# A change to a kernel

A Trainium2 kernel in Tile. Each change is traced through the code before it is run; then its result is given, and at the end why.

## The inputs

The reference program's inputs, by name, type and shape:

~~~text
x: float32 [8, 512, 512]
ctx_2048: float32 [8, 64, 512]
mask_BxS2_bk0: bool [8, 64]
L0_ffn_w1: float32 [2048, 512]
L0_ffn_g1: float32 [512]
L0_ffn_w2: float32 [2048, 512]
L0_ffn_g2: float32 [512]
L0_ffn_w3: float32 [512, 2048]
L0_ffn_g3: float32 [2048]
~~~

## The kernel

This version passes the check below. Lines that stand in the diff are not repeated here, as marked.

~~~python
# ... lines 1 to 3 stand in the diff
from concourse import mybir
from concourse._compat import with_exitstack
from concourse.masks import make_identity
# ... lines 7 to 23 stand in the diff
    tc: tile.TileContext,
    x: bass.AP,
    mem: bass.AP,
    mask: bass.AP,
    w1: bass.AP,
    g1: bass.AP,
    w2: bass.AP,
    g2: bass.AP,
    w3: bass.AP,
    g3: bass.AP,
    out: bass.AP,
):
    nc = tc.nc
    B, S, D = x.shape
    M = mem.shape[1]
    H = w1.shape[0]
    NC = S // P
# ... lines 41 to 356 stand in the diff
]
_OUTS = [((8, 512, 512), "float32")]
def kernel(**inputs):
    import numpy as _np
    import concourse.bacc as _bacc
    import concourse.tile as _tile
    from concourse import mybir as _mybir
    from concourse.bass_utils import run_bass_kernel_spmd as _run
    nc = _bacc.Bacc("TRN2", target_bir_lowering=False, num_devices=1)
    arrays, args = {}, []
    for name in _INS:
        a = _np.ascontiguousarray(inputs[name])
        arrays[f"in_{name}_dram"] = a
        args.append(nc.dram_tensor(f"in_{name}_dram", a.shape, _mybir.dt.from_np(a.dtype), kind="ExternalInput").ap())
    for i, (shape, dtype) in enumerate(_OUTS):
        dt = _mybir.dt.from_np(_np.dtype(dtype))
        args.append(nc.dram_tensor(f"out_{i}_dram", shape, dt, kind="ExternalOutput").ap())
    with _tile.TileContext(nc) as tc:
        kernel_body(tc, *args)
    r = _run(nc, [arrays], core_ids=[0])
    return r.results[0]["out_0_dram"]
~~~

## The check

Each version is built for the chip and then run in the instruction-level simulator with its race detector on. The run must end, and the outputs must be finite and agree with the reference within bounds. A version can fail by a data race, a semaphore race, a deadlock, NaN or inf, wrong values, a read of memory that it has not written, or a refusal by the build. The simulator fills memory that was never written with NaN and refuses most reads of bytes that still belong to an earlier tile. Tile gives a tile its slot at its first write; tiles of one tag take their slots in the order in which the code first writes them, while other ready work may be reordered; a deadlock over slots is found when the kernel is built.

## Change 1, to the kernel above

~~~diff
--- before.py
+++ after.py
@@ -1,3 +1,4 @@
+from collections import deque
 from contextlib import ExitStack
 import concourse.bass as bass
 import concourse.tile as tile
@@ -7,17 +8,17 @@
 F32 = mybir.dt.float32
 F16 = mybir.dt.float16
 BF16 = mybir.dt.bfloat16
+I32 = mybir.dt.int32
 U8 = mybir.dt.uint8
 AF = mybir.ActivationFunctionType
 ALU = mybir.AluOpType
 AX = mybir.AxisListType
 P = 128
-OFFSET = 1536.0
-MAGIC = float(2**23 + 0x6600)
 ROUND = float(3 * 2**22)
 LN_EPS = 1e-5
 EPS = 1e-8
 NEG = -1e30
+LN2 = 0.6931471805599453
 @with_exitstack
 def kernel_body(
     ctx: ExitStack,
@@ -41,316 +42,463 @@
     ND = D // P
     NH = H // P
     HC = 512
-    NHC = H // HC
+    HW = 1024
+    NW = H // HW
+    NK = 4
     const = ctx.enter_context(tc.tile_pool(name="const", bufs=1))
     wpool = ctx.enter_context(tc.tile_pool(name="wq", bufs=1))
-    xpool = ctx.enter_context(tc.tile_pool(name="x", bufs=B))
+    big = ctx.enter_context(tc.tile_pool(name="big", bufs=8))
     small = ctx.enter_context(tc.tile_pool(name="small", bufs=4))
-    ps_mm = ctx.enter_context(tc.tile_pool(name="ps_mm", bufs=4, space=bass.MemoryType.PSUM))
-    ps_tr = ctx.enter_context(tc.tile_pool(name="ps_tr", bufs=2, space=bass.MemoryType.PSUM))
-    ps_o = ctx.enter_context(tc.tile_pool(name="ps_o", bufs=2, space=bass.MemoryType.PSUM))
+    fp = ctx.enter_context(tc.tile_pool(name="fp", bufs=2))
+    att = ctx.enter_context(tc.tile_pool(name="att", bufs=2))
+    ps_mm = ctx.enter_context(tc.tile_pool(name="ps_mm", bufs=3, space=bass.MemoryType.PSUM))
+    ps_o = ctx.enter_context(tc.tile_pool(name="ps_o", bufs=1, space=bass.MemoryType.PSUM))
+    ps_a = ctx.enter_context(tc.tile_pool(name="ps_a", bufs=1, space=bass.MemoryType.PSUM))
+    def bcast(ap, shape):
+        return ap.rearrange("p (n o) -> p n o", o=1).broadcast_to(shape)
     ident = const.tile([P, P], F32, name="ident")
     make_identity(nc, ident)
-    ident_h = const.tile([P, P], F16, name="ident_h")
-    nc.vector.tensor_copy(ident_h, ident)
     ident_b = const.tile([P, P], BF16, name="ident_b")
     nc.vector.tensor_copy(ident_b, ident)
     mean_w = const.tile([P, P], F32, name="mean_w")
     nc.vector.memset(mean_w, 1.0 / (H * D))
+    ones = const.tile([2, P], F32, name="ones")
+    nc.vector.memset(ones, 1.0)
     neg_half = const.tile([P, NC], F32, name="neg_half")
     nc.vector.memset(neg_half, -0.5)
-    mask_u8 = const.tile([P, B, M], U8, name="mask_u8")
-    nc.gpsimd.dma_start(
-        mask_u8.rearrange("p b m -> p (b m)"),
-        mask.rearrange("b m -> (b m)").partition_broadcast(P),
-    )
-    keep = const.tile([P, B, M], F32, name="keep")
-    nc.vector.tensor_copy(keep, mask_u8)
+    round_c = const.tile([P, 1], F32, name="round_c")
+    nc.vector.memset(round_c, ROUND)
+    alpha = const.tile([P, 3], F32, name="alpha")
     mask_bias = const.tile([P, B, M], F32, name="mask_bias")
-    nc.vector.tensor_scalar(mask_bias, keep, -NEG, NEG, ALU.mult, ALU.add)
     valid = const.tile([P, B], F32, name="valid")
-    nc.vector.tensor_reduce(valid, keep, AX.X, ALU.max)
+    g_bc = const.tile([P, 2, D], F32, name="g_bc")
+    g3_bc = const.tile([P, H], F32, name="g3_bc")
     w1T = wpool.tile([P, ND, H], BF16, name="w1T")
     w2T = wpool.tile([P, ND, H], BF16, name="w2T")
     w3T = wpool.tile([P, NH, D], BF16, name="w3T")
-    w_mean = const.tile([P, 3], F32, name="w_mean")
-    alpha = const.tile([P, 3], F32, name="alpha")
-    xs = []
+    def masks():
+        mask_u8 = const.tile([P, B, M], U8, name="mask_u8")
+        nc.gpsimd.dma_start(
+            mask_u8.rearrange("p b m -> p (b m)"),
+            mask.rearrange("b m -> (b m)").partition_broadcast(P),
+        )
+        keep = att.tile([P, D], F32, tag="t", name="keep")
+        keep = keep.rearrange("p (b m) -> p b m", m=M)
+        nc.vector.tensor_copy(keep, mask_u8)
+        nc.vector.tensor_scalar(mask_bias, keep, -NEG, NEG, ALU.mult, ALU.add)
+        nc.vector.tensor_reduce(valid, keep, AX.X, ALU.max)
     def rsqrt(dst, src, n):
         nc.gpsimd.tensor_tensor(dst, src, neg_half[:, :n], ALU.pow)
-    with (
-        tc.tile_pool(name="raw", bufs=5) as rawp,
-        tc.tile_pool(name="att", bufs=2) as attp,
-        tc.tile_pool(name="att3", bufs=3) as att3,
-    ):
-        def load_x(b):
-            xt = xpool.tile([P, NC, D], F32, tag="x", name=f"x_{b}")
-            nc.gpsimd.dma_start(xt, x[b].rearrange("(p c) d -> p c d", c=NC))
-            mt = attp.tile([M, D], F32, tag="mem", name=f"mem_{b}", bufs=3)
-            nc.gpsimd.dma_start(mt, mem[b])
-            xs.append(xt)
-            return mt
-        def scores(b, mt):
-            xt = xs[b]
-            mTp = ps_tr.tile([P, ND, M], F32, tag="tr", name=f"mTp_{b}")
+    raw = {}
+    def load_w(i):
+        w = (w1, w2, w3)[i]
+        raw[i] = []
+        for k in range(NK):
+            t = big.tile([P, H], F32, tag="big", name=f"raw_{i}_{k}")
+            if i < 2:
+                rows = w[k * (H // NK) : (k + 1) * (H // NK), :]
+                nc.sync.dma_start(
+                    t.rearrange("p (j d) -> p j d", d=D), rows.rearrange("(j p) d -> p j d", p=P)
+                )
+            else:
+                nc.sync.dma_start(t, w[k * P : (k + 1) * P, :])
+            raw[i].append(t)
+    def quantise_w(i):
+        part = small.tile([P, NK], F32, tag="part", name=f"part_{i}")
+        for k in range(NK):
+            if k % 2:
+                nc.vector.tensor_reduce(
+                    part[:, k : k + 1], raw[i][k], AX.X, ALU.add, apply_absolute_value=True
+                )
+            else:
+                size = fp.tile([P, H], BF16, tag="hT", name=f"size_{i}_{k}", bufs=3)
+                nc.scalar.activation(size, raw[i][k], AF.Abs, accum_out=part[:, k : k + 1])
+            yield
+        tot = small.tile([P, 1], F32, tag="tot", name=f"tot_{i}")
+        nc.vector.tensor_reduce(tot, part, AX.X, ALU.add)
+        pm = ps_a.tile([P, 1], F32, tag="a", name=f"pm_{i}")
+        nc.tensor.matmul(pm, mean_w, tot, start=True, stop=True)
+        s = small.tile([P, 1], F32, tag="w_mean", name=f"w_mean_{i}")
+        nc.vector.tensor_copy(s, pm)
+        inv = small.tile([P, 1], F32, tag="inv", name=f"inv_{i}")
+        nc.vector.tensor_scalar(inv, s, EPS, None, ALU.add)
+        nc.vector.reciprocal(inv, inv)
+        yield
+        for k in range(NK):
+            t = raw[i][k]
+            nc.scalar.activation(t, t, AF.Tanh, scale=inv)
+            q = fp.tile([P, H], BF16, tag="hT", name=f"tq_{i}_{k}", bufs=3)
+            nc.vector.tensor_scalar(q, t, ROUND, -ROUND, ALU.add, ALU.add)
+            if i < 2:
+                pt = ps_mm.tile([P, ND, NK, P], BF16, tag="mm", name=f"pw_{i}_{k}")
+                for d in range(ND):
+                    for j in range(NK):
+                        at = j * D + d * P
+                        nc.tensor.transpose(pt[:, d, j, :], q[:, at : at + P], ident_b)
+                wT = (w1T, w2T)[i]
+                nc.vector.tensor_copy(
+                    wT[:, :, k * HC : (k + 1) * HC], pt.rearrange("p d j h -> p d (j h)")
+                )
+            else:
+                nc.sync.dma_start_transpose(w3T[:, :, k * P : (k + 1) * P], q)
+            if k == 0:
+                arctanh(i, s)
+            yield
+    def arctanh(i, s):
+        def t1(name, dt=F32):
+            return small.tile([P, 1], dt, tag="at_" + name, name=f"at_{name}_{i}", bufs=2)
+        den, y = t1("den"), t1("y")
+        nc.vector.tensor_scalar(den, s, -1.0, 1.0, ALU.mult, ALU.add)
+        rd = t1("rd")
+        nc.vector.reciprocal(rd, den)
+        nc.vector.scalar_tensor_tensor(y, s, 1.0, rd, ALU.add, ALU.mult)
+        ki, mi = t1("ki", I32), t1("mi", I32)
+        nc.vector.tensor_scalar(ki, y.bitcast(I32), 23, None, ALU.logical_shift_right)
+        nc.vector.tensor_scalar(
+            mi, y.bitcast(I32), 0x7FFFFF, 0x3F800000, ALU.bitwise_and, ALU.bitwise_or
+        )
+        kf = t1("kf")
+        nc.vector.tensor_copy(kf, ki)
+        nc.vector.tensor_scalar(kf, kf, -127.0, 0.5 * LN2, ALU.add, ALU.mult)
+        m = mi.bitcast(F32)
+        mp = t1("mp")
+        nc.vector.tensor_scalar(mp, m, 1.0, None, ALU.add)
+        nc.vector.reciprocal(mp, mp)
+        u = t1("u")
+        nc.vector.scalar_tensor_tensor(u, m, -1.0, mp, ALU.add, ALU.mult)
+        low, high = t1("low"), t1("high")
+        nc.vector.tensor_scalar(low, s, 0.25, None, ALU.is_lt)
+        nc.vector.tensor_scalar(high, s, 0.25, None, ALU.is_ge)
+        nc.vector.tensor_tensor(kf, kf, high, ALU.mult)
+        nc.vector.tensor_tensor(u, u, high, ALU.mult)
+        nc.vector.scalar_tensor_tensor(u, s, low, u, ALU.mult, ALU.add)
+        u2, ser = t1("u2"), t1("ser")
+        nc.vector.tensor_tensor(u2, u, u, ALU.mult)
+        nc.vector.tensor_scalar(ser, u2, 1.0 / 15, None, ALU.mult)
+        for n in (13, 11, 9, 7, 5, 3):
+            nc.vector.scalar_tensor_tensor(ser, ser, 1.0 / n, u2, ALU.add, ALU.mult)
+        nc.vector.scalar_tensor_tensor(ser, ser, 1.0, u, ALU.add, ALU.mult)
+        nc.vector.tensor_tensor(ser, ser, kf, ALU.add)
+        rt = t1("rt")
+        rsqrt(rt, den, 1)
+        nc.vector.scalar_tensor_tensor(ser, rt, 0.0, ser, ALU.mult, ALU.add)
+        nc.vector.tensor_scalar(alpha[:, i : i + 1], ser, 1.0 / 127, None, ALU.mult)
+    xs, mts = {}, {}
+    att_state = {}
+    def load_x(b):
+        mt = att.tile([P, D], F32, tag="mem", name=f"mem_{b}")
+        for half in range(2):
+            nc.sync.dma_start(mt[half * M : (half + 1) * M, :], mem[b])
+        mts[b] = mt
+        xt = big.tile([P, NC, D], F32, tag="big", name=f"x_{b}")
+        nc.sync.dma_start(xt, x[b].rearrange("(p c) d -> p c d", c=NC))
+        xs[b] = xt
+    def pre(b):
+        mt, xt = mts[b], xs[b]
+        amax = small.tile([P, 1], F32, tag="amax", name=f"amax_{b}")
+        nc.vector.tensor_reduce(amax, mt, AX.X, ALU.max, apply_absolute_value=True)
+        pr = ps_a.tile([1, P], F32, tag="a", name=f"pam_{b}")
+        nc.tensor.transpose(pr, amax, ident)
+        top = small.tile([1, 1], F32, tag="top", name=f"top_{b}")
+        nc.vector.tensor_reduce(top, pr, AX.X, ALU.max)
+        nc.vector.tensor_scalar(top, top, 2e-38, None, ALU.max)
+        nc.vector.tensor_scalar(
+            top.bitcast(I32), top.bitcast(I32), 0x7F800000, None, ALU.bitwise_and
+        )
+        pe = ps_a.tile([P, 1], F32, tag="a", name=f"pe_{b}")
+        nc.tensor.matmul(pe, ones[0:1, :], top, start=True, stop=True)
+        inv = small.tile([P, 1], F32, tag="minv", name=f"minv_{b}")
+        nc.vector.reciprocal(inv, pe)
+        scale = small.tile([P, 1], F32, tag="mscale", name=f"mscale_{b}")
+        nc.vector.tensor_scalar(scale, pe, float(D) ** -0.5, None, ALU.mult)
+        ve = small.tile([P, 1], F32, tag="ve", name=f"ve_{b}")
+        nc.vector.tensor_scalar(ve, pe, valid[:, b : b + 1], None, ALU.mult)
+        ms = att.tile([P, 2, D], F16, tag="ms", name=f"ms_{b}")
+        nc.scalar.activation(ms[:, 0, :], mt, AF.Copy, scale=inv)
+        nc.vector.scalar_tensor_tensor(ms[:, 1, :], mt, inv, ms[:, 0, :], ALU.mult, ALU.subtract)
+        mT = att.tile([P, 2 * ND, M], F16, tag="mT", name=f"mT_{b}")
+        nc.sync.dma_start_transpose(mT, ms[0:M, :, :].rearrange("p s d -> p (s d)"))
+        mT = mT.rearrange("p (s d) m -> p d s m", s=2)
+        yield
+        mv = small.tile([P, NC, 2], F32, tag="mv", name=f"mv_{b}")
+        for c in range(NC):
+            st = small.tile([P, 6], F32, tag="st", name=f"st_{b}_{c}")
+            nc.vector.bn_stats(st, xt[:, c, :])
+            nc.vector.bn_aggr(mv[:, c, :], st)
+            if c % 2:
+                yield
+        var = small.tile([P, NC], F32, tag="var", name=f"var_{b}")
+        nc.vector.tensor_scalar(var, mv[:, :, 1], LN_EPS, None, ALU.add)
+        rstd = small.tile([P, NC], F32, tag="rstd", name=f"rstd_{b}")
+        rsqrt(rstd, var, NC)
+        shift = small.tile([P, NC], F32, tag="shift", name=f"shift_{b}")
+        nc.vector.scalar_tensor_tensor(shift, mv[:, :, 0], -1.0, rstd, ALU.mult, ALU.mult)
+        psc = ps_a.tile([P, NC, 2, M], F32, tag="a", name=f"psc_{b}")
+        for c in range(NC):
+            t = att.tile([P, D], F32, tag="t", name=f"t_{b}_{c}")
+            nc.scalar.activation(
+                t, xt[:, c, :], AF.Identity, bias=shift[:, c : c + 1], scale=rstd[:, c : c + 1]
+            )
+            xh = att.tile([P, 2, D], F16, tag="xh", name=f"xh_{b}_{c}")
+            nc.scalar.copy(xh[:, 0, :], t)
+            nc.gpsimd.tensor_tensor(xh[:, 1, :], t, xh[:, 0, :], ALU.subtract)
+            xT = att.tile([P, 2 * ND, P], F16, tag="xT", name=f"xT_{b}_{c}")
+            nc.sync.dma_start_transpose(xT, xh.rearrange("p s d -> p (s d)"))
+            for n in range(2 * ND):
+                nc.tensor.matmul(
+                    psc[:, c, :, :].rearrange("p s m -> p (s m)"),
+                    xT[:, n, :],
+                    mT[:, n % ND, :, :],
+                    start=(n == 0),
+                    stop=(n == 2 * ND - 1),
+                )
+            yield
+        sc = att.tile([P, NC, M], F32, tag="sc", name=f"sc_{b}")
+        bias_b = mask_bias[:, b : b + 1, :].broadcast_to([P, NC, M])
+        nc.vector.scalar_tensor_tensor(sc, psc[:, :, 0, :], scale, bias_b, ALU.mult, ALU.add)
+        nc.vector.scalar_tensor_tensor(sc, psc[:, :, 1, :], scale, sc, ALU.mult, ALU.add)
+        mx = small.tile([P, NC], F32, tag="mx", name=f"mx_{b}")
+        nc.vector.tensor_reduce(mx, sc, AX.X, ALU.max)
+        nc.vector.tensor_tensor(sc, sc, bcast(mx, [P, NC, M]), ALU.subtract)
+        att_state[b] = (ms, sc, ve)
+        yield
+    def expo(b):
+        ms, sc, ve = att_state[b]
+        pr = att.tile([P, NC, M], F32, tag="pr", name=f"pr_{b}")
+        nc.scalar.activation(pr, sc, AF.Exp)
+        att_state[b] = (ms, pr, ve)
+    x_sum = {}
+    def post(b):
+        ms, pr, ve = att_state.pop(b)
+        xt = xs[b]
+        rs = small.tile([P, NC], F32, tag="rs", name=f"rs_{b}")
+        nc.vector.tensor_reduce(rs, pr, AX.X, ALU.add)
+        nc.vector.reciprocal(rs, rs)
+        nc.vector.tensor_scalar(rs, rs, ve, None, ALU.mult)
+        ph = att.tile([P, NC, 2, M], F16, tag="ph", name=f"ph_{b}")
+        nc.scalar.copy(ph[:, :, 0, :], pr)
+        nc.vector.tensor_tensor(ph[:, :, 1, :], pr, ph[:, :, 0, :], ALU.subtract)
+        pT = att.tile([P, NC, P], F16, tag="pT", name=f"pT_{b}")
+        nc.sync.dma_start_transpose(pT, ph.rearrange("p c s m -> p (c s m)"))
+        xsum = small.tile([P, NC], F32, tag="xsum", name=f"xsum_{b}")
+        yield
+        for c in range(NC):
+            po = ps_a.tile([P, D], F32, tag="a", name=f"pr_{b}_{c}")
+            for s in range(2):
+                nc.tensor.matmul(po, pT[:, c, :], ms[:, s, :], start=(s == 0), stop=(s == 1))
+            nc.vector.scalar_tensor_tensor(
+                xt[:, c, :], po, rs[:, c : c + 1], xt[:, c, :], ALU.mult, ALU.add,
+                accum_out=xsum[:, c : c + 1],
+            )
+            yield
+        x_sum[b] = xsum
+    ready = {}
+    def quantise_x(b):
+        xt, xsum = xs[b], x_sum.pop(b)
+        nmean = small.tile([P, NC], F32, tag="nmean", name=f"nmean_{b}")
+        nc.vector.tensor_scalar(nmean, xsum, -1.0 / D, None, ALU.mult)
+        for half in range(2):
+            u = f"{b}_{half}"
+            ss = small.tile([P, 2], F32, tag="xss", name=f"xss_{u}")
+            am = small.tile([P, 2, 2], F32, tag="am", name=f"am_{u}")
+            zs = []
+            for i in range(2):
+                c = 2 * half + i
+                xm = fp.tile([P, 1, D], F32, tag="xm", name=f"xm_{b}_{c}")
+                nc.scalar.activation(
+                    xm[:, 0, :], xt[:, c, :], AF.Identity, bias=nmean[:, c : c + 1]
+                )
+                sq = fp.tile([P, HW], BF16, tag="sq", name=f"xsq_{b}_{c}", bufs=1)
+                nc.scalar.activation(
+                    sq[:, :D], xm[:, 0, :], AF.Square, accum_out=ss[:, i : i + 1]
+                )
+                z = fp.tile([P, 2, D], F32, tag="z", name=f"z_{b}_{c}")
+                nc.gpsimd.tensor_tensor(z, xm.broadcast_to([P, 2, D]), g_bc, ALU.mult)
+                nc.vector.tensor_reduce(
+                    am[:, i, :], z, AX.X, ALU.max, apply_absolute_value=True
+                )
+                zs.append(z)
+                yield
+            rr = small.tile([P, 2], F32, tag="rr", name=f"rr_{u}")
+            nc.vector.tensor_scalar(rr, ss, EPS / D, LN_EPS * EPS, ALU.mult, ALU.add)
+            nc.vector.scalar_tensor_tensor(rr, ss, 1.0 / D, rr, ALU.mult, ALU.add)
+            rsqrt(rr, rr, 2)
+            rb = bcast(rr, [P, 2, 2])
+            nc.vector.tensor_tensor(am, am, rb, ALU.mult)
+            nc.vector.tensor_scalar(am, am, 1e-4, None, ALU.max)
+            qs = small.tile([P, 2, 2], F32, tag="qs", name=f"qs_{u}")
+            nc.vector.reciprocal(qs, am)
+            nc.vector.scalar_tensor_tensor(qs, qs, 127.0, rb, ALU.mult, ALU.mult)
+            fac = small.tile([P, 2, 2], F32, tag="fac", name=f"fac_{u}", bufs=5)
+            nc.vector.tensor_tensor(
+                fac, am,
+                alpha[:, 0:2].rearrange("p (o n) -> p o n", o=1).broadcast_to([P, 2, 2]),
+                ALU.mult,
+            )
+            yield
+            for i in range(2):
+                c = 2 * half + i
+                z = zs[i]
+                for g in range(2):
+                    nc.scalar.activation(
+                        z[:, g, :], z[:, g, :], AF.Identity, bias=round_c, scale=qs[:, i, g : g + 1]
+                    )
+                zq = z.rearrange("p g d -> p (g d)").bitcast(BF16)[:, : 2 * D]
+                nc.gpsimd.tensor_scalar(
+                    zq, z.rearrange("p g d -> p (g d)"), 1.0, -ROUND, ALU.mult, ALU.add
+                )
+                zT = fp.tile([P, 2 * ND, P], BF16, tag="zT", name=f"zT_{b}_{c}", bufs=5)
+                nc.sync.dma_start_transpose(zT, zq)
+                ready[b, c] = (zT, fac[:, i, :])
+                yield
+    pending = deque()
+    def down_quarter(state, q):
+        b, c, hT, hfac, po = state
+        for n in range(q * NH // 4, (q + 1) * NH // 4):
+            nc.tensor.matmul(po, hT[:, n, :], w3T[:, n, :], start=(n == 0), stop=(n == NH - 1))
+    def down_end(state):
+        b, c, hT, hfac, po = state
+        xt = xs[b][:, c, :]
+        nc.vector.scalar_tensor_tensor(xt, po, hfac, xt, ALU.mult, ALU.add)
+        if b == B - 1:
+            nc.sync.dma_start(out[b].rearrange("(p c) d -> p c d", c=NC)[:, c, :], xt)
+        elif c == NC - 1:
+            nc.sync.dma_start(out[b].rearrange("(p c) d -> p c d", c=NC), xs[b])
+    def up(b, c, between):
+        zT, fac = ready.pop((b, c))
+        u = f"{b}_{c}"
+        h = big.tile([P, H], F32, tag="big", name=f"h_{u}")
+        ss = small.tile([P, NW], F32, tag="ss", name=f"ss_{u}")
+        am = small.tile([P, NW], F32, tag="ham", name=f"ham_{u}")
+        def linear(g, j):
+            ps = ps_mm.tile([P, HW], F32, tag="mm", name=f"p{g}_{u}_{j}")
+            wT = (w1T, w2T)[g]
             for d in range(ND):
-                nc.tensor.transpose(mTp[:, d, :], mt[:, d * P : (d + 1) * P], ident[:M, :M])
-            mT = attp.tile([P, ND, M], F32, tag="mT", name=f"mT_{b}")
-            nc.scalar.copy(mT, mTp)
-            mv = small.tile([P, NC, 2], F32, tag="mv", name=f"mv_{b}")
-            for c in range(NC):
-                st = small.tile([P, 6], F32, tag="st", name=f"st_{b}_{c}")
-                nc.vector.bn_stats(st, xt[:, c, :])
-                nc.vector.bn_aggr(mv[:, c, :], st)
-            var = small.tile([P, NC], F32, tag="var", name=f"var_{b}")
-            nc.vector.tensor_scalar(var, mv[:, :, 1], LN_EPS, None, ALU.add)
-            rstd = small.tile([P, NC], F32, tag="rstd", name=f"rstd_{b}")
-            rsqrt(rstd, var, NC)
-            psc = ps_mm.tile([P, NC, M], F32, tag="mm", name=f"psc_{b}")
-            for c in range(NC):
-                xl = att3.tile([P, D], F32, tag="xl", name=f"xl_{b}_{c}")
-                nc.vector.tensor_scalar(
-                    xl, xt[:, c, :], mv[:, c, 0:1], rstd[:, c : c + 1], ALU.subtract, ALU.mult
-                )
-                xTp = ps_tr.tile([P, ND, P], F32, tag="tr", name=f"xTp_{b}_{c}")
-                for d in range(ND):
-                    nc.tensor.transpose(xTp[:, d, :], xl[:, d * P : (d + 1) * P], ident)
-                xT = att3.tile([P, ND, P], F32, tag="xT", name=f"xT_{b}_{c}")
-                nc.scalar.copy(xT, xTp)
-                for d in range(ND):
+                for k in range(HW // HC):
+                    at = j * HW + k * HC
                     nc.tensor.matmul(
-                        psc[:, c, :], xT[:, d, :], mT[:, d, :], start=(d == 0), stop=(d == ND - 1)
+                        ps[:, k * HC : (k + 1) * HC], zT[:, g * ND + d, :], wT[:, d, at : at + HC],
+                        start=(d == 0), stop=(d == ND - 1),
                     )
-            sc = attp.tile([P, NC, M], F32, tag="sc", name=f"sc_{b}")
-            bias_b = mask_bias[:, b : b + 1, :].broadcast_to([P, NC, M])
-            nc.vector.scalar_tensor_tensor(sc, psc, float(D) ** -0.5, bias_b, ALU.mult, ALU.add)
-            mx = small.tile([P, NC], F32, tag="mx", name=f"mx_{b}")
-            nc.vector.tensor_reduce(mx, sc, AX.X, ALU.max)
-            nc.vector.tensor_tensor(
-                sc, sc, mx.rearrange("p (c o) -> p c o", o=1).broadcast_to([P, NC, M]), ALU.subtract
+            return ps
+        def gate(j, pa):
+            sil = fp.tile([P, HW], F32, tag="sil", name=f"sil_{u}_{j}")
+            nc.scalar.activation(sil, pa, AF.Silu, scale=fac[:, 0:1])
+            return sil
+        def combine(j, pb, sil):
+            cols = slice(j * HW, (j + 1) * HW)
+            nc.vector.scalar_tensor_tensor(h[:, cols], pb, fac[:, 1:2], sil, ALU.mult, ALU.mult)
+            sq = fp.tile([P, HW], BF16, tag="sq", name=f"sq_{u}_{j}", bufs=1)
+            nc.scalar.activation(sq, h[:, cols], AF.Square, accum_out=ss[:, j : j + 1])
+            nc.gpsimd.tensor_tensor(h[:, cols], h[:, cols], g3_bc[:, cols], ALU.mult)
+            nc.vector.tensor_reduce(
+                am[:, j : j + 1], h[:, cols], AX.X, ALU.max, apply_absolute_value=True
             )
-            pr = attp.tile([P, NC, M], F32, tag="pr", name=f"pr_{b}")
-            nc.scalar.activation(pr, sc, AF.Exp)
-            sm = small.tile([P, NC], F32, tag="sm", name=f"sm_{b}")
-            nc.vector.tensor_reduce(sm, pr, AX.X, ALU.add)
-            rs = small.tile([P, NC], F32, tag="rs", name=f"rs_{b}")
-            nc.vector.reciprocal(rs, sm)
-            nc.vector.tensor_scalar(rs, rs, valid[:, b : b + 1], None, ALU.mult)
-            return b, mt, pr, rs
-        def readout(b, mt, pr, rs):
-            xt = xs[b]
-            pTp = ps_tr.tile([M, NC, P], F32, tag="tr", name=f"pTp_{b}")
-            for c in range(NC):
-                nc.tensor.transpose(pTp[:, c, :], pr[:, c, :], ident)
-            pT = attp.tile([M, NC, P], F32, tag="pT", name=f"pT_{b}")
-            nc.scalar.copy(pT, pTp)
-            for c in range(NC):
-                po = ps_o.tile([P, D], F32, tag="o", name=f"pr_{b}_{c}")
-                nc.tensor.matmul(po, pT[:, c, :], mt, start=True, stop=True)
-                nc.vector.scalar_tensor_tensor(
-                    xt[:, c, :], po, rs[:, c : c + 1], xt[:, c, :], ALU.mult, ALU.add
-                )
-        NK = 4
-        raw = {}
-        def load_w(i):
-            w = (w1, w2, w3)[i]
-            raw[i] = []
-            for k in range(NK):
-                t = rawp.tile([P, H * D // P // NK], F32, tag="raw", name=f"raw_{i}_{k}")
-                if i < 2:
-                    rows = w[k * (H // NK) : (k + 1) * (H // NK), :]
-                    nc.sync.dma_start(
-                        t.rearrange("p (j d) -> p j d", d=D),
-                        rows.rearrange("(j p) d -> p j d", p=P),
-                    )
-                else:
-                    nc.sync.dma_start(t, w[k * P : (k + 1) * P, :])
-                raw[i].append(t)
-        def mean_abs(i):
-            part = small.tile([P, NK], F32, tag="part", name=f"part_{i}")
-            for k in range(NK):
-                size = attp.tile([P, raw[i][k].shape[1]], BF16, tag="tq", name=f"size_{i}_{k}")
-                nc.scalar.activation(size, raw[i][k], AF.Abs, accum_out=part[:, k : k + 1])
-            tot = small.tile([P, 1], F32, tag="tot", name=f"tot_{i}")
-            nc.vector.tensor_reduce(tot, part, AX.X, ALU.add)
-            pm = ps_mm.tile([P, 1], F32, tag="mm", name=f"pm_{i}")
-            nc.tensor.matmul(pm, mean_w, tot, start=True, stop=True)
-            nc.vector.tensor_copy(w_mean[:, i : i + 1], pm)
-        def ternary(i):
-            inv = small.tile([P, 1], F32, tag="inv", name=f"inv_{i}")
-            nc.vector.tensor_scalar(inv, w_mean[:, i : i + 1], EPS, None, ALU.add)
-            nc.vector.reciprocal(inv, inv)
-            for k in range(NK):
-                t = raw[i][k]
-                nc.scalar.activation(t, t, AF.Tanh, scale=inv)
-                q = attp.tile([P, t.shape[1]], BF16, tag="tq", name=f"tq_{i}_{k}")
-                nc.vector.tensor_scalar(q, t, ROUND, -ROUND, ALU.add, ALU.add)
-                for half in range(2):
-                    pt = ps_tr.tile([P, 8, P], BF16, tag="tr", name=f"pw_{i}_{k}_{half}")
-                    for n in range(8):
-                        if i < 2:
-                            d, j = 2 * half + n // 4, n % 4
-                            at = j * D + d * P
-                        else:
-                            at = (8 * half + n) * P
-                        nc.tensor.transpose(pt[:, n, :], q[:, at : at + P], ident_b)
-                    if i < 2:
-                        wT = (w1T, w2T)[i]
-                        nc.scalar.copy(
-                            wT[:, 2 * half : 2 * half + 2, k * HC : (k + 1) * HC],
-                            pt.rearrange("p (d j) h -> p d (j h)", d=2),
-                        )
-                    else:
-                        nc.scalar.copy(
-                            w3T[:, 8 * half : 8 * half + 8, k * P : (k + 1) * P], pt
-                        )
-        def arctanh():
-            s2 = small.tile([P, 3], F32, name="at_s2")
-            nc.vector.tensor_tensor(s2, w_mean, w_mean, ALU.mult)
-            ser = small.tile([P, 3], F32, name="at_ser")
-            nc.vector.tensor_scalar(ser, s2, 1.0 / 15, None, ALU.mult)
-            for n in (13, 11, 9, 7, 5, 3):
-                nc.vector.scalar_tensor_tensor(ser, ser, 1.0 / n, s2, ALU.add, ALU.mult)
-            nc.vector.scalar_tensor_tensor(ser, ser, 1.0, w_mean, ALU.add, ALU.mult)
-            den = small.tile([P, 3], F32, name="at_den")
-            nc.vector.tensor_scalar(den, w_mean, -1.0, 1.0, ALU.mult, ALU.add)
-            nc.vector.reciprocal(den, den)
-            arg = small.tile([P, 3], F32, name="at_arg")
-            nc.vector.scalar_tensor_tensor(arg, w_mean, 1.0, den, ALU.add, ALU.mult)
-            log = small.tile([P, 3], F32, name="at_log")
-            nc.scalar.activation(log, arg, AF.Ln)
-            low = small.tile([P, 3], F32, name="at_low")
-            nc.vector.tensor_scalar(low, w_mean, 0.25, None, ALU.is_lt)
-            high = small.tile([P, 3], F32, name="at_high")
-            nc.vector.tensor_scalar(high, w_mean, 0.25, 0.5, ALU.is_ge, ALU.mult)
-            nc.vector.tensor_tensor(ser, ser, low, ALU.mult)
-            nc.vector.tensor_tensor(log, log, high, ALU.mult)
-            nc.vector.tensor_tensor(ser, ser, log, ALU.add)
-            nc.vector.tensor_scalar(alpha, ser, 1.0 / 127, None, ALU.mult)
-        mts = [load_x(0), load_x(1)]
-        for i in range(3):
-            load_w(i)
-        weights = {1: (mean_abs, 0), 2: (ternary, 0), 3: (mean_abs, 1), 4: (ternary, 1),
-                   5: (mean_abs, 2), 6: (ternary, 2)}
-        pending = None
-        for b in range(B):
+        if (b, c) == (0, 0):
+            sils = [gate(j, linear(0, j)) for j in range(NW)]
+            for j in range(NW):
+                combine(j, linear(1, j), sils[j])
+                between(2 * j)
+                between(2 * j + 1)
+        else:
+            for j in range(NW):
+                pa = linear(0, j)
+                sil = gate(j, pa)
+                between(2 * j)
+                pb = linear(1, j)
+                combine(j, pb, sil)
+                between(2 * j + 1)
+        sm = small.tile([P, 2], F32, tag="sm", name=f"sm_{u}")
+        nc.vector.tensor_reduce(sm[:, 0:1], ss, AX.X, ALU.add)
+        nc.vector.tensor_reduce(sm[:, 1:2], am, AX.X, ALU.max)
+        rr = small.tile([P, 1], F32, tag="hrr", name=f"hrr_{u}")
+        nc.vector.tensor_scalar(rr, sm[:, 0:1], 1.0 / H, EPS, ALU.mult, ALU.add)
+        rsqrt(rr, rr, 1)
+        top = small.tile([P, 1], F32, tag="htop", name=f"htop_{u}")
+        nc.vector.tensor_scalar(top, sm[:, 1:2], rr, 1e-4, ALU.mult, ALU.max)
+        qs = small.tile([P, 1], F32, tag="hqs", name=f"hqs_{u}")
+        nc.vector.reciprocal(qs, top)
+        nc.vector.tensor_scalar(qs, qs, 127.0, rr, ALU.mult, ALU.mult)
+        hfac = small.tile([P, 1], F32, tag="hfac", name=f"hfac_{u}", bufs=6)
+        nc.vector.tensor_tensor(hfac, top, alpha[:, 2:3], ALU.mult)
+        nc.scalar.activation(h, h, AF.Identity, bias=round_c, scale=qs)
+        hq = h.bitcast(BF16)[:, :H]
+        nc.vector.tensor_scalar(hq, h, -ROUND, None, ALU.add)
+        hT = fp.tile([P, H], BF16, tag="hT", name=f"hT_{u}", bufs=3)
+        hT = hT.rearrange("p (n t) -> p n t", t=P)
+        nc.sync.dma_start_transpose(hT, hq)
+        pending.append((b, c, hT, hfac))
+    def whole(*steps):
+        for s in steps:
+            for _ in s:
+                pass
+    load_x(0)
+    masks()
+    load_w(0)
+    load_w(1)
+    for g, src in enumerate((g1, g2)):
+        nc.gpsimd.dma_start(g_bc[:, g, :], src.partition_broadcast(P))
+    nc.gpsimd.dma_start(g3_bc, g3.partition_broadcast(P))
+    whole(pre(0))
+    expo(0)
+    whole(post(0))
+    whole(quantise_w(0))
+    whole(quantise_x(0))
+    whole(quantise_w(1))
+    load_w(2)
+    load_x(1)
+    def chain(*steps):
+        for g in steps:
+            yield from g
+    def once(f, *a):
+        f(*a)
+        yield
+    def work(b):
+        steps = []
+        if b == 0:
+            steps += [quantise_w(2), pre(1), once(expo, 1)]
+        if b % 2:
             if b + 2 < B:
-                mts.append(load_x(b + 2))
-            state = scores(b, mts[b])
-            if pending is not None:
-                readout(*pending)
-            pending = state
-            if b in weights:
-                step, i = weights[b]
-                step(i)
-        readout(*pending)
-        arctanh()
-    gains = ctx.enter_context(tc.tile_pool(name="gains", bufs=1))
-    g_bc = gains.tile([P, 2, D], F32, name="g_bc")
-    g3_bc = gains.tile([P, H], F32, name="g3_bc")
-    nc.gpsimd.dma_start(g_bc[:, 0, :], g1.partition_broadcast(P))
-    nc.gpsimd.dma_start(g_bc[:, 1, :], g2.partition_broadcast(P))
-    nc.gpsimd.dma_start(g3_bc, g3.partition_broadcast(P))
-    f2 = ctx.enter_context(tc.tile_pool(name="f2", bufs=2))
-    f3 = ctx.enter_context(tc.tile_pool(name="f3", bufs=3))
-    def low_half(t):
-        return t.bitcast(F16).rearrange("p (n two) -> p n two", two=2)[:, :, 0]
-    def quantise_x(b, c):
-        xt = xs[b][:, c, :]
-        u = f"{b}_{c}"
-        st = small.tile([P, 6], F32, tag="st", name=f"fst_{u}")
-        nc.vector.bn_stats(st, xt)
-        mv = small.tile([P, 2], F32, tag="fmv", name=f"fmv_{u}")
-        nc.vector.bn_aggr(mv, st)
-        rr = small.tile([P, 1], F32, tag="rr", name=f"rr_{u}")
-        nc.vector.tensor_scalar(rr, mv[:, 1:2], LN_EPS, EPS, ALU.add, ALU.mult)
-        nc.vector.tensor_tensor(rr, rr, mv[:, 1:2], ALU.add)
-        rsqrt(rr, rr, 1)
-        z = f3.tile([P, 2, D], F32, tag="z", name=f"z_{u}")
-        for g in range(2):
-            nc.vector.scalar_tensor_tensor(
-                z[:, g, :], xt, mv[:, 0:1], g_bc[:, g, :], ALU.subtract, ALU.mult
-            )
-        am = small.tile([P, 2], F32, tag="am", name=f"am_{u}")
-        nc.vector.tensor_reduce(am, z, AX.X, ALU.max, apply_absolute_value=True)
-        nc.vector.tensor_scalar(am, am, rr, 1e-4, ALU.mult, ALU.max)
-        qs = small.tile([P, 2], F32, tag="qs", name=f"qs_{u}")
-        nc.vector.reciprocal(qs, am)
-        nc.vector.tensor_scalar(qs, qs, 127.0, rr, ALU.mult, ALU.mult)
-        fac = small.tile([P, 2], F32, tag="fac", name=f"fac_{u}")
-        nc.vector.tensor_tensor(fac, am, alpha[:, 0:2], ALU.mult)
-        zp = ps_tr.tile([P, 2 * ND, P], F16, tag="tr", name=f"zp_{u}")
-        for g in range(2):
-            nc.vector.tensor_scalar(
-                z[:, g, :], z[:, g, :], qs[:, g : g + 1], MAGIC, ALU.mult, ALU.add
-            )
-            zl = low_half(z[:, g, :])
-            for d in range(ND):
-                nc.tensor.transpose(zp[:, g * ND + d, :], zl[:, d * P : (d + 1) * P], ident_h)
-        zT = f3.tile([P, 2 * ND, P], BF16, tag="zT", name=f"zT_{u}")
-        nc.vector.tensor_scalar(zT, zp, -OFFSET, None, ALU.add)
-        return zT, fac
-    def up(b, c, zT, fac):
-        u = f"{b}_{c}"
-        h = f2.tile([P, H], F32, tag="h", name=f"h_{u}")
-        hg = f2.tile([P, H], F32, tag="hg", name=f"hg_{u}", bufs=3)
-        for j in range(NHC):
-            cols = slice(j * HC, (j + 1) * HC)
-            pa = ps_mm.tile([P, HC], F32, tag="mm", name=f"pa_{u}_{j}")
-            pb = ps_mm.tile([P, HC], F32, tag="mm", name=f"pb_{u}_{j}")
-            for g, (ps, wT) in enumerate(((pa, w1T), (pb, w2T))):
-                for d in range(ND):
-                    nc.tensor.matmul(
-                        ps, zT[:, g * ND + d, :], wT[:, d, cols], start=(d == 0), stop=(d == ND - 1)
-                    )
-            sil = f3.tile([P, HC], F32, tag="sil", name=f"sil_{u}_{j}")
-            nc.scalar.activation(sil, pa, AF.Silu, scale=fac[:, 0:1])
-            nc.vector.scalar_tensor_tensor(h[:, cols], pb, fac[:, 1:2], sil, ALU.mult, ALU.mult)
-            nc.gpsimd.tensor_tensor(hg[:, cols], h[:, cols], g3_bc[:, cols], ALU.mult)
-        ss = small.tile([P, 1], F32, tag="ss", name=f"ss_{u}")
-        nc.scalar.activation(h, h, AF.Square, accum_out=ss)
-        rr = small.tile([P, 1], F32, tag="hrr", name=f"hrr_{u}")
-        nc.vector.tensor_scalar(rr, ss, 1.0 / H, EPS, ALU.mult, ALU.add)
-        rsqrt(rr, rr, 1)
-        am = small.tile([P, 1], F32, tag="ham", name=f"ham_{u}")
-        nc.vector.tensor_reduce(am, hg, AX.X, ALU.max, apply_absolute_value=True)
-        nc.vector.tensor_scalar(am, am, rr, 1e-4, ALU.mult, ALU.max)
-        qs = small.tile([P, 1], F32, tag="hqs", name=f"hqs_{u}")
-        nc.vector.reciprocal(qs, am)
-        nc.vector.tensor_scalar(qs, qs, 127.0, rr, ALU.mult, ALU.mult)
-        hfac = small.tile([P, 1], F32, tag="hfac", name=f"hfac_{u}")
-        nc.vector.tensor_tensor(hfac, am, alpha[:, 2:3], ALU.mult)
-        nc.gpsimd.tensor_scalar(hg, hg, qs, MAGIC, ALU.mult, ALU.add)
-        return hg, hfac
-    def down(b, c, hg, hfac):
-        u = f"{b}_{c}"
-        xt = xs[b][:, c, :]
-        hl = low_half(hg)
-        hT = f2.tile([P, NH, P], BF16, tag="hT", name=f"hT_{u}")
-        po = ps_o.tile([P, D], F32, tag="o", name=f"po_{u}")
-        for half in range(2):
-            hp = ps_tr.tile([P, NH // 2, P], F16, tag="tr", name=f"hp_{u}_{half}")
-            first = half * (NH // 2)
-            for n in range(NH // 2):
-                at = (first + n) * P
-                nc.tensor.transpose(hp[:, n, :], hl[:, at : at + P], ident_h)
-            nc.scalar.add(hT[:, first : first + NH // 2, :], hp, -OFFSET)
-        for n in range(NH):
-            nc.tensor.matmul(po, hT[:, n, :], w3T[:, n, :], start=(n == 0), stop=(n == NH - 1))
-        nc.vector.scalar_tensor_tensor(xt, po, hfac, xt, ALU.mult, ALU.add)
-        if c == NC - 1:
-            nc.sync.dma_start(out[b].rearrange("(p c) d -> p c d", c=NC), xs[b])
-    tiles = [(b, c) for b in range(B) for c in range(NC)]
-    ready = quantise_x(*tiles[0])
-    pending = []
-    for n, t in enumerate(tiles):
-        pending.append((*t, *up(*t, *ready)))
-        if n + 1 < len(tiles):
-            ready = quantise_x(*tiles[n + 1])
-        if len(pending) > 2:
-            down(*pending.pop(0))
-    for p in pending:
-        down(*p)
+                steps.append(pre(b + 2))
+            for k in (b + 1, b + 2):
+                if k < B:
+                    steps.append(once(expo, k))
+        elif b + 2 < B:
+            steps.append(once(load_x, b + 2))
+        if b + 1 < B:
+            steps += [post(b + 1), quantise_x(b + 1)]
+        if b % 2 == 0 and b + 2 < B:
+            steps += [pre(b + 2)]
+            if b + 3 < B:
+                steps.append(once(load_x, b + 3))
+        return chain(*steps)
+    LAG = 2
+    STEPS = {0: 3}
+    for b in range(B):
+        todo = work(b)
+        for c in range(NC):
+            state = None
+            if len(pending) >= LAG:
+                bb, cc, hT, hfac = pending.popleft()
+                po = ps_o.tile([P, D], F32, tag="o", name=f"po_{bb}_{cc}")
+                state = (bb, cc, hT, hfac, po)
+            def between(q):
+                if state is not None:
+                    down_quarter(state, q)
+                    if q == 3:
+                        down_end(state)
+                for _ in range(STEPS.get(b, 2)):
+                    next(todo, None)
+            up(b, c, between)
+        for _ in todo:
+            pass
+    while pending:
+        bb, cc, hT, hfac = pending.popleft()
+        po = ps_o.tile([P, D], F32, tag="o", name=f"po_{bb}_{cc}")
+        state = (bb, cc, hT, hfac, po)
+        for q in range(4):
+            down_quarter(state, q)
+        down_end(state)
 _INS = [
     "x", "ctx_2048", "mask_BxS2_bk0",
     "L0_ffn_w1", "L0_ffn_g1", "L0_ffn_w2", "L0_ffn_g2", "L0_ffn_w3", "L0_ffn_g3",
~~~

### Trace

1. The diff, in order.
 - Imports and constants: `deque`, `I32` and `LN2` come in, `OFFSET` and `MAGIC` go.
 - Pools: `big` (8 slots), `fp`, `att`. PSUM becomes `ps_mm` 3, `ps_o` 1, `ps_a` 1.
 - Const: `ones`, `round_c`, `alpha`, `g_bc`, `g3_bc`. The mask work moves into `masks()`.
 - Weights: `load_w`, `quantise_w` (a generator) and `arctanh(i, s)`, which writes one column of `alpha`. The old single `arctanh()` wrote all three.
 - Attention: `load_x`, `pre`, `expo`, `post`, with fp16 high/low splits and DMA transposes.
 - FFN: `quantise_x(b)`, `up`, `down_quarter`, `down_end`.
 - Driver: a prologue of `whole(...)` calls, then `work(b)` chains with `LAG = 2`.

2. Shapes. `out` gives B=8, S=512, D=512. The view of `keep` as `(b m)` over D columns matches `mask_u8` when M=64. H=2048 fits `mean_w`, the raw tiles and the passing layout. So NC=4, ND=4, NH=16, NW=2.

3. SBUF bytes per partition.
 - const: 512+256+512+512+32+32+32+2048+32+4096+8192+512 = 16768.
 - wq: 3×16384 = 49152. big: 8×8192 = 65536.
 - fp: hT 12288, xm 4096, sq 2048, z 8192, zT 10240, sil 8192 = 45056.
 - att: t, mem, ms, xh and xT at 4096 each; mT, sc, pr, ph and pT at 2048 each = 30720.
 - small, padded to 32: 28 tags ×128 = 3584, fac 160, hfac 192, thirteen `at_` tags ×64 = 832, so 4768.
 - Sum 212000. The Trainium skill's SBUF page leaves about 208 KiB = 212992 usable. It fits with about 800 bytes to spare.

4. PSUM. `ps_mm` tiles of 1024 fp32 are 4096 bytes, two banks, times 3 = 6. `ps_o` 1 and `ps_a` 1 make 8. Each matmul into `ps[:, k * HC : (k + 1) * HC]` stays in one bank. `pw` is 4×4×128 bf16 = 4096 bytes, and each 256-byte transpose stays inside a bank. `psc` is 4×2×64 fp32 = 2048 bytes. Its four groups run one after another on disjoint columns, so a later start flag clears only bits of finished groups.

5. Can `ps_a` with one slot cycle? Inside `pre`, `pam`, `pe` and `psc` follow each other. `pe` is read by `inv`, `scale` and `ve` before `psc` begins. The chain runs `pre`, `post` and `quantise_w` serially, so no second "a" tile is wanted while `psc` is open.

6. `big` order: x_0, raw_0_0..3, raw_1_0..3 are nine tiles for eight slots. raw_1_3 waits for a raw_0 slot. That release needs `quantise_w(0)`, whose `pm` follows the `ps_a` tiles of `pre(0)` and `post(0)`, which need DMA transposes on sync. Those transposes do not depend on raw_1_3, and ready work may go ahead of it, so there is no cycle. Later at most four x tiles are alive, leaving four slots for `h`.

7. `zT` with five slots, at b=2. The chain is `load_x(4)` 1, `post(3)` 5, `quantise_x(3)` 10, at eight steps per c. zT_3_3 is made in up(2,1) and needs the slot of zT_2_2, read in up(2,2). up(2,2) does not need zT_3_3, so this is a stall without a cycle. At b=0, with 12 steps per c, zT_3 of batch 1 comes at the fourth `between` of up(0,2), after the reads of zT_0_2.

8. Attention algebra. `pT[q, c, p]` has q = (s m), and `ms` holds the memory in both partition halves, so the product sums high and low parts. `psc` sums x high and x low against m high and m low, and `scale` restores the power of two. The values agree with the old scores. `dma_start_transpose` is issued only on sync, so the two-stream corruption warning does not apply.

9. `alpha` is now written one column at a time, so who writes each column before its first read? The allocation is `alpha = const.tile([P, 3], F32, name="alpha")`, with no memset. The only writer is `nc.vector.tensor_scalar(alpha[:, i : i + 1], ser, 1.0 / 127, ...)` in `arctanh(i, s)`, called at `k == 0` of `quantise_w(i)`.

10. The prologue by hand: `whole(quantise_w(0))` writes column 0 only. Then `whole(quantise_x(0))` runs. At half 0 it executes `nc.vector.tensor_tensor(fac, am, alpha[:, 0:2]...broadcast_to([P, 2, 2]), ALU.mult)`, which reads columns 0 and 1. Only after that comes `whole(quantise_w(1))`, whose `arctanh(1, s)` writes column 1. Half 1 of `quantise_x(0)` repeats the same read.

11. Could scheduling save it? The write of column 1 follows the read in the code, so the tracker records write-after-read and holds the write behind the read. No earlier write of column 1 exists. The read meets never-written bytes on every schedule. `fac[:, i, 1]` becomes NaN, and `combine` multiplies `pb` by `fac[:, 1:2]`, so batch 0 would carry NaN on to `out[0]`.

12. Column 2: `hfac` reads `alpha[:, 2:3]` at the end of up(0,0). `STEPS = {0: 3}` gives 12 steps there. `quantise_w(2)` has 4+1+4 = 9 yields, and `arctanh(2, s)` runs in the sixth, in `between(1)`. That column is written in time. For b=1, `quantise_x(1)` comes after `quantise_w(1)`, so only batch 0 is hit.

13. In-place narrowing: `hq = h.bitcast(BF16)[:, :H]` is written by VectorE from `h`. The Trainium skill's VectorE page warns that in 2x_2P mode the second port writes its half while the first still reads. That half lands on bytes 2048..4095 of the source, elements 512..1023, which the first port may not have reached. This is a chip hazard that comes later than step 10; whether the simulator models it is not shown.

14. Weighing: space, banks, slot order and generator order hold up. The certain and earliest fault is the read of `alpha[:, 1:2]` in `quantise_x(0)` before any write to it. Its symptom is NaN, but its nature is a read of never-written memory. The forecast is a failure of that kind, with a NaN report as the nearest alternative.

Verdict before the run: it reads memory that it has not written, or goes out of bounds (chance of passing: 4 in 100).

### Result

The version read memory that it had not written, or went out of bounds.

~~~text
RuntimeError: Attempt to read data for sbuf tensor alpha_97 (id: 12) accessed memory that's partially uninitialized
~~~

## Trying a fix

Step 10 found this: the partially uninitialized `alpha_97` is the tile `alpha`, read through `alpha[:, 0:2]` with column 1 unwritten. The repair must place `arctanh(1, s)` before that read; swapping two prologue calls does so, whereas a memset would leave a wrong factor.

~~~diff
--- before.py
+++ after.py
@@ -444,6 +444,6 @@
     whole(post(0))
     whole(quantise_w(0))
+    whole(quantise_w(1))
     whole(quantise_x(0))
-    whole(quantise_w(1))
     load_w(2)
     load_x(1)
~~~

Both halves of `quantise_x(0)` now read columns that `arctanh(0, s)` and `arctanh(1, s)` have written, and column 2 is still written in `between(1)` before `hfac` reads it. No tile is added, and the order within `big` and `zT` stays. The remaining risk is a fault that the early stop hid, such as the in-place narrowing into `hq` or a value bound in the attention path. Chance of passing: 84 in 100.

The patched version stopped with an error in the simulator.

~~~text
RuntimeError: an output partially overlaps an input of the same instruction, and the vector engine reads the input through two read interfaces, one per half of the outermost free dim longer than 1 (contiguous dims merged, first half rounded up): one half would read bytes that the other half writes, or that it has itself already written. Use disjoint tensors, an exact alias, or a layout in which each half of the output overlaps only the same half of the input and every byte is written after it is read.
~~~

### A second try, on top of the first

The run shows that the first fault is gone and that another, which it hid, now shows: the one trace step 13 suspected. The message gives no line, but the only VectorE output partly overlapping its input is `hq = h.bitcast(BF16)[:, :H]`, written from `h`. With H=2048, `hq` covers bytes 0 to 4095 of an 8192-byte row. The second interface starts at element 1024 and writes bytes 2048 to 4095, which hold input elements 512 to 1023 of the first half. A repair must narrow in one ascending stream or into other bytes. Only about 800 bytes per partition are spare, too few for a 4096-byte tile, so GpSimd takes it, in the form already used for `zq`, which `up` needs first.

~~~diff
--- before.py
+++ after.py
@@ -424,5 +424,5 @@
         nc.scalar.activation(h, h, AF.Identity, bias=round_c, scale=qs)
         hq = h.bitcast(BF16)[:, :H]
-        nc.vector.tensor_scalar(hq, h, -ROUND, None, ALU.add)
+        nc.gpsimd.tensor_scalar(hq, h, 1.0, -ROUND, ALU.mult, ALU.add)
         hT = fp.tile([P, H], BF16, tag="hT", name=f"hT_{u}", bufs=3)
         hT = hT.rearrange("p (n t) -> p n t", t=P)
~~~

The narrowing leaves the engine with two read interfaces; each 2-byte write then lands at or below input already consumed. Multiplying by 1.0 changes nothing, and subtracting `ROUND` is exact, so the integers reaching `hT` stay as intended. `h` is in SBUF, which GpSimd can access, and no tile is added. Wrong values further on, in the down product or in later batches, could still be hidden, but the `zq` precedent weighs for a pass. Chance of passing: 88 in 100.

The patched version passed the check.

The run confirms that both faults are gone in the simulator; the patched version was not run on a chip. The patch cures them: column 1 of `alpha` is written before `fac` reads it, and VectorE no longer narrows `h` over itself. The second hunk was run only on top of the first. Given up are `quantise_x(0)` being traced ahead of the second weight's quantising, and the narrowing on VectorE. The second try listed too few repairs: the message also allows a layout in which each half of the output overlaps only the same half of the input and every byte is written after it is read.

## Why change 1 failed

By the check, most reads, this one of `alpha` included, must find their bytes already written, and Tile's dependencies follow traced order. Earlier, one `arctanh()` wrote all of `alpha` before the first `quantise_x`. A chip would be harmed too: batch 0's second factor would come from leftover bytes (not run).

The Trainium skill's VectorE page gives the second rule: in a two-port mode both halves of an input stream at once, so an output that falls on the other half of its input is unsafe. Earlier, `hg` was rewritten at its own addresses and `low_half` only viewed it.

The trace in hindsight. Steps 9 to 11 decided the first result: one writer per column, then the prologue order, then the remark that tracking cannot pull a later write forward. The NaN of steps 11 and 14 did not appear: the simulator refused the read itself, so nothing was carried to `fac` or `out[0]`. On recount the space sum is again 212000 bytes, and column 2 is written at the sixth step, in `between(1)`.

Step 13 held the second fault and left open whether the simulator models it; the first try's run shows that it does. The old form was not run on a chip.

To carry over. When a helper that filled a whole constant tile is split into per-column calls interleaved with its consumers, list for each consumer the columns it reads, and check that each column's writer is traced before that read, in the prologue or later. When a VectorE instruction that can run in a two-port mode has an output that partly overlaps its input, check that neither half's output falls on the other half's input and that every byte is written after it is read.
